# A change to a kernel

A Trainium2 kernel in raw Bass. Each change is traced through the code before it is run; then its result is given, and at the end why.

## The kernel

This version passes the check below. Parts that the changes do not touch are left out, as marked.

~~~python
import concourse.bass as bass
from concourse import mybir
from contextlib import ExitStack
P = 128
TILES = 8
W = 96
RING = 4
CB = 4
CH = CB * P
HT = 16
PAD_DST = 16384
PAD_LIMIT = 8192
EPS = 1e-5
def gnn_program(nc, x, src, dst, edge, W1, b1, W2, b2, W_msg, b_msg, W_upd, b_upd, gamma, beta, out):
    f32, i32, bf16 = mybir.dt.float32, mybir.dt.int32, mybir.dt.bfloat16
    ALU, ACT, AX = mybir.AluOpType, mybir.ActivationFunctionType, mybir.AxisListType
    N = x.shape[0]
    E = src.shape[0]
    SE = P * TILES
    NS = -(-E // (SE * RING)) * RING
    FULL = E // SE
    LAST = E - FULL * SE
    assert NS == FULL + 1 and LAST > 0 and NS <= P
    BODIES = NS // RING
    NCH = -(-N // CH)
    NB = NCH * CB
    NP = NB * P
    assert NCH >= 5 and NS == 2 * RING * NCH
# ... lines 29 to 39 stand in the diff
            return ctx.enter_context(nc.sbuf_tensor(name, shape, dt))
        def sem(name):
            return ctx.enter_context(nc.semaphore(name))
        w1 = sb("w1", [P, P])
        w2 = sb("w2", [P, P])
        w_node = sb("w_node", [P, 2 * P])
        w_edge = sb("w_edge", [P, P])
        w_mean = sb("w_mean", [P, P])
        b1_col = sb("b1_col", [P, 1])
        b2_bc = sb("b2_bc", [P, P])
        bmsg_bc = sb("bmsg_bc", [P, P])
        bupd_col = sb("bupd_col", [P, 1])
        gamma_bc = sb("gamma_bc", [P, P])
        beta_bc = sb("beta_bc", [P, P])
        ident = sb("ident", [P, P])
        ones = sb("ones", [P, P])
        zeros = sb("zeros", [P, CH])
# ... lines 57 to 63 left out
        eps_col = sb("eps_col", [P, 1])
# ... lines 65 to 75 left out
        x_sb = sb("x_sb", [P, NB, P])
        acc = sb("acc", [P, NP])
        dinv_bc = sb("dinv_bc", [P, NP])
        rc_bc = sb("rc_bc", [P, NP])
        node_u = sb("node_u", [P, NB, P])
        hT_all = node_u[:, :, :].rearrange("p b f -> p (b f)")
        hb_all = dinv_bc[:, :].rearrange("p (b f) -> p b f", f=P)
        count = sb("count", [P, NB])
        dinv = sb("dinv", [P, NB])
# ... lines 85 to 87 left out
        rstd = sb("rstd", [P, NB])
        nmr = sb("nmr", [P, NB])
        acc_bf = acc[:, :].bitcast(bf16)
        iota_hist = acc_bf[:, 0:P * HT].rearrange("p (v t) -> p v t", t=HT)
        oh_lo = acc_bf[:, P * HT:3 * P * HT].rearrange("p (h v t) -> p h v t", h=2, t=HT)
        oh_hi = acc_bf[:, 3 * P * HT:(3 * P + 2 * HI) * HT].rearrange("p (h v t) -> p h v t", h=2, t=HT)
        C = NS * TILES
        assert 4 * C <= NP
        dst_col, hi_i, lo_i = [dinv_bc[:, n * C:(n + 1) * C].bitcast(i32) for n in range(3)]
        hilo = dinv_bc[:, 3 * C:4 * C].bitcast(bf16)
# ... lines 98 to 103 left out
        edgeT = sb("edgeT", [P, 2, CH])
        oh = sb("oh", [P, TILES, W])
        z = sb("z", [P, 2, CH])
        st = sb("st", [P, 2, CH])
        hT = sb("hT", [P, 2, CH])
        y = sb("y", [P, 2, CH])
        stats = sb("stats", [P, 2, CB, 6])
        cmv = sb("cmv", [P, 2, CB, 2])
        cstd = sb("cstd", [P, 2, CB])
        crstd = sb("crstd", [P, 2, CB])
        cnmr = sb("cnmr", [P, 2, CB])
        banks = [ctx.enter_context(nc.psum_tensor(f"bank{i}", [P, 512], f32)) for i in range(8)]
# ... lines 116 to 134 left out
        s_u = sem("s_u")
        s_t1 = sem("s_t1")
        s_stored = sem("s_stored")
        s_selfT = sem("s_selfT")
        s_acc0 = sem("s_acc0")
        s_diag = sem("s_diag")
        s_dbc = sem("s_dbc")
        s_dbcc = sem("s_dbcc")
        s_xb = sem("s_xb")
# ... lines 144 to 149 left out
        s_z = sem("s_z")
        s_zr = sem("s_zr")
        s_zw = sem("s_zw")
        s_t = sem("s_t")
        s_c = {n: sem("s_c_" + n) for n in
               ("z", "tr", "zero", "x2", "bn", "std", "rstd", "h", "hT", "hTc", "hTa", "hw", "t3", "hb")}
# ... lines 156 to 173 left out
        s_own = sem("s_own")
# ... lines 175 to 180 left out
        s_d = {n: sem("s_d_" + n) for n in
               ("z", "mm", "u", "tr", "bn", "std", "rstd", "n", "g", "b", "fin")}
        s_started_act = sem("s_started_act")
        end_banks = [banks[7], banks[0]]
        block = ctx.enter_context(nc.Block())
        def bc_free(ap, n):
# ... lines 187 to 196 stand in the diff
            lags = [lag for lag, _ in steps]
            def turn(t):
                for lag, step in steps:
                    c = t - lag
                    if 0 <= c < NCH:
                        step(c, c, c % 2, c // 2)
            first = max(lags) + 2
            pairs = max(0, (NCH - first - peel) // 2)
            if pairs < 2:
                pairs = 0
            for t in range(first if pairs else NCH + max(lags)):
                turn(t)
            if pairs:
                with eng.Fori(1, pairs + 1) as i:
                    for b in range(2):
                        for lag, step in steps:
                            at = first - 2 + b - lag
                            step(2 * i + at, 2, at % 2, i + at // 2)
                for t in range(first + 2 * pairs, NCH + max(lags)):
                    turn(t)
# ... lines 217 to 251 stand in the diff
        N_BIASES = 6
        def from_psum(b):
            return [banks[b + h][:, :].rearrange("p (j s) -> p s j", s=P)[:, 0:NS, :] for h in range(2)]
        @block.sync
        def _(sp):
            sp.wait_ge(s_pad, 1)
            rows = FULL * SE
            sp.dma_start(dst_rows[0:FULL, :], dst[0:rows].rearrange("(s e) -> s e", e=SE)).then_inc(s_idx[0], 16)
            sp.dma_start(dst_rows[FULL:NS, SE - LAST:SE], dst[rows:E].rearrange("(s e) -> s e", s=1)).then_inc(s_idx[0], 16)
            sp.dma_start(src_rows[0:FULL, :], src[0:rows].rearrange("(s e) -> s e", e=SE)).then_inc(s_idx[1], 16)
            sp.dma_start(src_rows[FULL:NS, :], src[E - SE:E].rearrange("(s e) -> s e", s=1)).then_inc(s_idx[1], 16)
            sp.wait_ge(s_pad, 2)
            sp.dma_start(x_sb[:, 0:XB, :], x[0:XB * P, :].rearrange("(b p) f -> p b f", p=P)).then_inc(s_x, 16)
            sp.dma_start(x_sb[0:XR, XB, :], x[XB * P:N, :]).then_inc(s_x, 16)
            def load_edges(i, u, row, wait):
                if wait:
                    sp.wait_ge(s_eT, 2 * RING * i - 2 * RING + 2 * u + 2)
                sp.dma_start(edges[:, u, :, :].rearrange("p j f -> p (j f)"),
# ... lines 270 to 277 stand in the diff
                load_edges(0, u, slice(u * SE, (u + 1) * SE), False)
            with sp.Fori(1, BODIES - 1) as i:
                for u in range(RING):
                    load_edges(i, u, bass.ds(i * (RING * SE) + u * SE, SE), True)
            i = BODIES - 1
            for u in range(RING):
# ... lines 284 to 290 stand in the diff
            pool.memset(x_sb[:, XB:NB, :], 0.0).then_inc(s_pad, 1)
            pool.iota(iota_i[:, :], pattern=[[1, P]], base=0, channel_multiplier=0).then_inc(s_pool0, 1)
            pool.iota(window_i[:, :], pattern=[[W, NW]], base=0, channel_multiplier=0).then_inc(s_pool0, 1)
            pool.iota(least_i[:, :], pattern=[[0, 1]], base=-CH, channel_multiplier=CH // (2 * RING)).then_inc(s_pool0, 1)
# ... lines 295 to 299 left out
            pool.memset(zeros[:, :], 0.0).then_inc(s_pool0, 1)
            pool.memset(eps_col[:, :], EPS).then_inc(s_pool0, 1)
            next_supertile = counter(pool, s_started_pool)
            def gather_phase(ph):
                def body(i, first, last):
                    for u in range(RING):
# ... lines 306 to 312 stand in the diff
                                out=G[:, u, j, :], out_offset=None, in_=tables[ph % 2],
                                in_offset=bass.IndirectOffsetOnAxis(ap=idx_ring[:, u, j:j + 1], axis=0),
                            ).then_inc(s_g[u], 16)
                gather_loop(pool, body)
            for ph in range(3):
                gather_phase(ph)
        @block.scalar
        def _(act):
            for dram, tile in ((W1, w1[:, :]), (W2, w2[:, :]),
                               (W_msg[0:P, :], w_node[:, 0:P]), (W_upd[0:P, :], w_node[:, P:2 * P]),
                               (W_msg[P:2 * P, :], w_edge[:, :]), (W_upd[P:2 * P, :], w_mean[:, :])):
                act.dma_start(tile, dram).then_inc(s_loads, 16)
            for dram, tile in ((b1, b1_col), (b_upd, bupd_col)):
                act.dma_start(tile[:, :], dram.rearrange("(p o) -> p o", o=1)).then_inc(s_loads, 16)
            for dram, tile in ((b2, b2_bc), (b_msg, bmsg_bc), (gamma, gamma_bc), (beta, beta_bc)):
                act.dma_start(tile[:, :], dram.rearrange("(o f) -> o f", o=1).to_broadcast([P, P])).then_inc(s_loads, 16)
            act.wait_ge(s_idx[1], 32)
            act.activation(src_f, src_rows, ACT.Copy).then_inc(s_srcf, 1)
            act.wait_ge(s_idxT, 2)
            for b, ps in enumerate(from_psum(2)):
                last = act.activation(src_col[:, :, 4 * b:4 * b + 4], ps, ACT.Copy)
# ... lines 334 to 336 left out
            def first_mean(c, n, h, m):
                for k in range(CB):
                    last = act.activation(node_u[:, bass.ds(c * CB + k, 1), :], x_sb[:, bass.ds(c * CB + k, 1), :],
                                          ACT.Copy, scale=-1.0 / P,
                                          accum_out=neg_mean[:, bass.ds(c * CB + k, 1)])
                last.then_inc(s_mean, 1)
            def first_squares(c, n, h, m):
                act.wait_ge(s_mean, c + 1)
                for k in range(CB):
                    last = act.activation(rc_bc[:, bass.ds((c * CB + k) * P, P)], x_sb[:, c * CB + k, :], ACT.Square,
                                          bias=neg_mean[:, bass.ds(c * CB + k, 1)],
                                          accum_out=sq_sum[:, bass.ds(c * CB + k, 1)])
                last.then_inc(s_sq, 1)
            pipeline(act, (0, first_mean), (1, first_squares))
            act.wait_ge(s_sq, NCH)
            act.activation(rstd[:, :], sq_sum[:, :], ACT.Sqrt, scale=1.0 / P, bias=eps_col[:, 0:1]).then_inc(s_std, 1)
            act.wait_ge(s_rstd, 2)
            def first_h(c, n, h, m):
                if n >= 2:
                    act.wait_ge(s_hTp, c - 1)
                for k in range(CB):
                    last = act.activation(z[:, h, k * P:(k + 1) * P], x_sb[:, c * CB + k, :], ACT.Relu,
                                          scale=rstd[:, bass.ds(c * CB + k, 1)], bias=nmr[:, bass.ds(c * CB + k, 1)])
                last.then_inc(s_h, 1)
            def first_hT(c, n, h, m):
                act.wait_ge(s_hTp, c + 1)
                if n >= 2:
                    act.wait_ge(s_hw, c - 1)
# ... lines 365 to 371 stand in the diff
                    act.activation(dinv[:, :], count[:, :], ACT.Sqrt, bias=ones[:, 0:1]).then_inc(s_sdeg, 1)
            pipeline(act, (0, first_h), (1, degree_root), (1, first_hT), (2, first_hw), peel=1)
            def fill_indices(ph, i, u, first):
                if not (ph == 0 and first):
                    act.wait_ge(s_g[u], 16 * TILES * i + 16 * TILES * BODIES * ph)
                act.activation(idx_ring[:, u, :], src_col[:, RING * i + u, :], ACT.Copy).then_inc(s_idxr, 1)
            act.wait_ge(s_srccol, 1)
            for u in range(RING):
                fill_indices(0, 0, u, True)
            def copy_own(c, n, h, m):
# ... lines 382 to 396 stand in the diff
                if not last:
                    fill_indices(ph, i + 1, u, False)
                elif ph < 2:
                    fill_indices(ph + 1, 0, u, True)
            def gcn_phase(ph, *steps):
                def body(i, first, last):
                    for u in range(RING):
# ... lines 404 to 439 stand in the diff
                    n = 2 * RING * i + 2 * u + half
                    act.wait_ge(s_eT, n + 1)
                    if not first:
                        act.wait_ge(s_m, n - 1)
                    act.activation(edgeT[:, half], banks[half][:, :], ACT.Copy).then_inc(s_eTc, 1)
            copy_edges(0, 0, True)
            def message_body(i, first, last):
                for u in range(RING):
                    if not (last and u == RING - 1):
                        copy_edges(i if u < RING - 1 else i + 1, (u + 1) % RING, False)
                    for half in range(2):
                        act.wait_ge(s_msum, 2 * RING * i + 2 * u + half + 1)
# ... lines 452 to 478 stand in the diff
        @block.tensor
        def _(pe):
            pe.wait_ge(s_pool0, 8)
            pe.wait_ge(s_dve0, 1)
            for j in range(TILES):
                last = pe.transpose(banks[j // 4][:, (j % 4) * P:(j % 4) * P + NS],
# ... lines 485 to 488 left out
            for j in range(TILES):
                last = pe.transpose(banks[2 + j // 4][:, (j % 4) * P:(j % 4) * P + NS],
# ... lines 491 to 493 left out
            def hist(g, h, start, stop):
                pe.wait_ge(s_hist, g + 1)
                for t in range(HT):
                    last = pe.matmul(banks[7][:, 0:HI], oh_lo[:, h, :, t], oh_hi[:, h, :, t],
                                     start=start and t == 0, stop=stop and t == HT - 1)
                last.then_inc(s_histmm, 1)
            def first_tr(c, n, h, m):
# ... lines 501 to 505 left out
                for k in range(CB):
                    last = pe.transpose(banks[h][:, k * P:(k + 1) * P], z[:, h, k * P:(k + 1) * P], ident[:, :])
                last.then_inc(s_hTp, 1)
            def first_mm(c, n, h, m):
# ... lines 510 to 512 left out
                if n >= 2:
                    pe.wait_ge(s_u, c - 1)
                for k in range(CB):
                    last = pe.matmul(banks[2 + h][:, k * P:(k + 1) * P], hT[:, h, k * P:(k + 1) * P], w1[:, :],
# ... lines 517 to 520 left out
            with pe.Fori(1, LEAD) as i:
                hist(2 * i, 0, False, False)
                hist(2 * i + 1, 1, False, False)
            def beside(c, n, h, m):
                hist(2 * c + 2 * LEAD, 0, False, False)
                hist(2 * c + 2 * LEAD + 1, 1, False, n == NCH - 1)
                first_tr(c, n, h, m)
            pipeline(pe, (0, beside), (1, first_mm), peel=1)
            def own_rows(c, n, h, m):
                pe.wait_ge(s_own, c + 1)
                if n == 0:
                    pe.wait_ge(s_u, NCH)
                if n >= 2:
                    pe.wait_ge(s_acc0, c - 1)
                for k in range(CB):
                    last = pe.transpose(banks[h][:, k * P:(k + 1) * P], st[:, h, k * P:(k + 1) * P], ident[:, :])
                last.then_inc(s_selfT, 1)
            chunks(pe, own_rows)
            pe.wait_ge(s_span, 1)
            pe.transpose(banks[4][0:1, 0:NS], base_span[:, 0:1], ident[0:NS, 0:NS])
            pe.transpose(banks[4][0:1, P:P + NS], base_span[:, 1:2], ident[0:NS, 0:NS]).then_inc(s_base, 1)
            pe.wait_ge(s_flag, 1)
            pe.matmul(banks[5][0:NS, 0:1], ones[0:1, 0:NS], is_banded[0:1, 0:1], start=True, stop=True).then_inc(s_band, 1)
            pe.wait_ge(s_rel, 1)
            for j in range(TILES):
                last = pe.transpose(banks[4 + j // 4][:, (j % 4) * P:(j % 4) * P + NS],
# ... lines 547 to 549 left out
            def broadcasts(ph):
                def broadcast_rows(c, n, h, m):
                    pe.wait_ge(s_diag, ph * NCH + c + 1)
                    if ph or n >= 2:
                        pe.wait_ge(s_dbcc, ph * NCH + (c - 1 if n >= 2 else 0))
                    pe.matmul(banks[2 + h][:, :], ones[:, :], z[:, h], start=True, stop=True).then_inc(s_dbc, 1)
                chunks(pe, broadcast_rows)
# ... lines 557 to 561 left out
            def sum_supertile(u):
                next_supertile()
                with pe.Fori(0, nwin):
# ... lines 565 to 567 left out
                    for j in range(TILES):
                        last = pe.matmul(banks[6][:, 0:W], G[:, u, j, :], oh[:, j, :], start=j == 0, stop=j == TILES - 1)
                    last.then_inc(s_agg, 1)
            def gcn_phase(ph, *steps):
                def body(i, first, last):
                    for u in range(RING):
# ... lines 574 to 606 stand in the diff
            gcn_phase(1, third_tr, third_hT, third_mm)
            def transpose_edges(i, u, n):
                pe.wait_ge(s_e[u], 16 * i + 16)
                for half in range(2):
                    if n >= 1:
                        pe.wait_ge(s_eTc, 2 * RING * i + 2 * u + half - 1)
                    for k in range(4):
                        last = pe.transpose(banks[half][:, k * P:(k + 1) * P], edges[:, u, 4 * half + k, :], ident[:, :])
                    last.then_inc(s_eT, 1)
            def edge_products(i, u, n):
                for half in range(2):
                    m = 2 * RING * i + 2 * u + half
                    pe.wait_ge(s_eTc, m + 1)
                    if n >= 2:
                        pe.wait_ge(s_msum, m - 3)
                    for k in range(4):
# ... lines 623 to 630 stand in the diff
                for u in range(RING):
                    if not (last and u == RING - 1):
                        nxt = (i if u < RING - 1 else i + 1, (u + 1) % RING)
                        n = u + 1 if first else 9
                        transpose_edges(*nxt, n)
# ... lines 636 to 647 stand in the diff
            gather_loop(pe, message_body, nwin, (end_update, end_tr))
        @block.vector
        def _(dve):
            next_step = counter(dve, s_started_dve)
            dve.wait_ge(s_pool0, 3)
            dve.tensor_copy(iota_hist, bc_free(iota_i[:, :], HT))
# ... lines 654 to 671 left out
            def hist(g, h, wait):
                if wait:
                    dve.wait_ge(s_histmm, g - 1)
                dve.tensor_tensor(oh_lo[:, h], lo_col[:, bass.ds(g * HT, HT)].rearrange("p (o t) -> p o t", o=1).to_broadcast([P, P, HT]),
                                  iota_hist, ALU.is_equal)
                dve.tensor_tensor(oh_hi[:, h], hi_col[:, bass.ds(g * HT, HT)].rearrange("p (o t) -> p o t", o=1).to_broadcast([P, HI, HT]),
                                  iota_hist[:, 0:HI, :], ALU.is_equal).then_inc(s_hist, 1)
            hist(0, 0, False)
            hist(1, 1, False)
            with dve.Fori(1, LEAD) as i:
# ... lines 682 to 684 left out
            dve.reciprocal(rstd[:, :], rstd[:, :]).then_inc(s_rstd, 1)
            dve.wait_ge(s_rstd, 1)
            dve.tensor_tensor(nmr[:, :], neg_mean[:, :], rstd[:, :], ALU.mult).then_inc(s_rstd, 1)
            with dve.Fori(LEAD, GROUPS // 2) as i:
# ... lines 689 to 691 left out
            dve.tensor_copy(count[:, 0:HI], banks[7][:, 0:HI]).then_inc(s_degree, 1)
            dve.wait_ge(s_degree, 1)
            dve.wait_ge(s_sdeg, 1)
            dve.reciprocal(dinv[:, :], dinv[:, :]).then_inc(s_small, 1)
# ... lines 696 to 702 stand in the diff
            dve.tensor_reduce(base_span[:, 0:1], dst_f, AX.X, ALU.min).then_inc(s_red, 1)
            dve.wait_ge(s_srccol, 1)
            dve.scalar_tensor_tensor(src_f, dst_f, float(PAD_LIMIT), dst_f,
                                     ALU.is_lt, ALU.mult).then_inc(s_red, 1)
            dve.wait_ge(s_red, 2)
            dve.tensor_reduce(base_used[:, 0:1], src_f, AX.X, ALU.max).then_inc(s_red, 1)
            dve.tensor_scalar(early[:, :], base_span[:, 0:1], least_f[:, 0:1], float(PAD_LIMIT),
                              ALU.is_lt, ALU.mult).then_inc(s_red, 1)
            dve.wait_ge(s_red, 4)
            dve.tensor_tensor(base_used[:, 0:1], base_used[:, 0:1], early[:, 0:1], ALU.add).then_inc(s_red, 1)
# ... lines 713 to 717 left out
            dve.tensor_reduce(span_max[:, :], banks[4][0:1, P:P + NS], AX.X, ALU.max).then_inc(s_small, 1)
# ... lines 719 to 721 left out
            dve.tensor_scalar(nwin_f[:, :], is_banded[:, :], float(1 - NW), float(NW), ALU.mult, ALU.add).then_inc(s_small, 1)
            dve.tensor_scalar(base_row_f[:, :], banks[4][0:1, 0:NS], is_banded[0:1, 0:1], None, ALU.mult).then_inc(s_small, 1)
# ... lines 724 to 727 left out
            dve.tensor_tensor(base_used[:, :], banks[5][0:NS, 0:1], base_span[:, 0:1], ALU.mult).then_inc(s_red, 1)
# ... lines 729 to 734 left out
            def diagonals(ph, value):
                def diagonal(c, n, h, m):
                    if ph or n >= 2:
                        dve.wait_ge(s_dbc, ph * NCH + (c - 1 if n >= 2 else 0))
                    dve.tensor_tensor(q3(z[:, h]), bc_mid(ident[:, :], CB), bc_free(value[:, bass.ds(c * CB, CB)], P),
# ... lines 740 to 746 stand in the diff
            nwin = dve.value_load(nwin_i[0:1, 0:1], min_val=1, max_val=NW)
            done = dve.alloc_register("windows_dve")
            dve.reg_mov(done, 0)
            def sum_supertile(s):
                base = dve.value_load(base_row[0:1, bass.ds(s, 1)], min_val=0, max_val=N - 1)
                with dve.Fori(0, nwin) as k:
                    dve.reg_add(done, done, 1)
                    d = dve.snap(done)
                    dve.scalar_tensor_tensor(oh[:, :, :], rel_col[:, bass.ds(s, 1), :].rearrange("p s (j o) -> p (s j) o", o=1).to_broadcast([P, TILES, W]),
                                             window_off[:, bass.ds(k, 1)], bc_mid(iota_w[:, :], TILES),
                                             ALU.subtract, ALU.is_equal).then_inc(s_oh, 1)
                    start = nc.s_assert_within(base + k * W, 0, NP - W, skip_runtime_bounds_check_because="base is 0 where k is above 0")
                    dve.wait_ge(s_agg, d)
                    dve.tensor_tensor(acc[:, bass.ds(start, W)], acc[:, bass.ds(start, W)], banks[6][:, 0:W],
                                      ALU.add).then_inc(s_added, 1)
# ... lines 762 to 823 stand in the diff
                    for half in range(2):
                        dve.wait_ge(s_m, 2 * RING * i + 2 * u + half + 1)
# ... lines 826 to 848 stand in the diff
        "L1_gnn_W_msg", "L1_gnn_b_msg", "L1_gnn_W_upd", "L1_gnn_b_upd", "L1_gnn_gamma", "L1_gnn_beta"]
def kernel(**inputs):
    import numpy as _np
# ... lines 852 to 856 left out
    for name in _INS:
        a = _np.ascontiguousarray(inputs[name])
        arrays[f"in_{name}"] = a
        args.append(nc.dram_tensor(f"in_{name}", a.shape, _mybir.dt.from_np(a.dtype), kind="ExternalInput").ap())
    shape = inputs["x"].shape
    args.append(nc.dram_tensor("out_x", tuple(shape), _mybir.dt.float32, kind="ExternalOutput").ap())
# ... lines 863 to 865 left out
~~~

## The check

Each version is built for the chip and then run in the instruction-level simulator with its race detector on. The run must end, and the outputs must be finite and agree with the reference within bounds. A version can fail by a data race, a semaphore race, a deadlock, NaN or inf, wrong values, a read of memory that it has not written, or a refusal by the build. The simulator fills memory that was never written with NaN and refuses most reads of bytes that still belong to an earlier tile.

## Change 1, to the kernel above

~~~diff
--- before.py
+++ after.py
@@ -29,11 +29,14 @@
     XB = N // P
     XR = N - XB * P
     HI = -(-N // P)
+    HALF = (NCH - 2) * CB
+    TAIL = HI - (NCH - 1) * CB
+    UNITS = NCH + 1
     NW = -(-N // W)
     assert NW * W <= NP and N - 1 + W <= NP and N < PAD_LIMIT
     GROUPS = NS * TILES // HT
     assert GROUPS % 2 == 0 and GROUPS >= 6
-    tables = [nc.dram_tensor(f"table{n}", (NP, P), f32, kind="Internal").ap() for n in range(2)]
+    tables = [nc.dram_tensor(f"table{n}", (HI * P, P), f32, kind="Internal").ap() for n in range(2)]
     ctx = ExitStack()
     with ctx:
         def sb(name, shape, dt=f32):
@@ -187,10 +190,14 @@
             return ap.rearrange("p (k o) -> p k o", o=1).to_broadcast([ap.shape[0], ap.shape[1], n])
         def bc_mid(ap, k):
             return ap.rearrange("p (o n) -> p o n", o=1).to_broadcast([ap.shape[0], k, ap.shape[1]])
-        def cols(ap, c):
-            return ap[:, bass.ds(c * CH, CH)]
-        def blk(ap, c):
-            return ap[:, bass.ds(c * CB, CB)]
+        def node_cols(ap, b, blocks):
+            return ap[:, bass.ds(b * P, blocks * P)]
+        def node_blocks(ap, b, blocks):
+            return ap[:, bass.ds(b, blocks)]
+        def chunk_cols(ap, c):
+            return node_cols(ap, c * CB, CB)
+        def chunk_blocks(ap, c):
+            return node_blocks(ap, c * CB, CB)
         def q3(ap):
             return ap.rearrange("p (k f) -> p k f", f=P)
         def pipeline(eng, *steps, peel=0):
@@ -217,35 +224,38 @@
         def chunks(eng, step):
             pipeline(eng, (0, step))
         def gather_loop(eng, body, fast=None, steps=()):
-            def turn(j, first=False, last=False):
-                body(2 * j, first, False)
-                body(2 * j + 1, False, last)
-            turn(0, first=True)
+            def unit(n, b, blocks):
+                for step in steps:
+                    step(n, b, 0, blocks)
+            body(0, True, False)
+            body(1, False, False)
             if steps:
                 with eng.If(fast == 1):
                     with eng.Fori(1, NCH - 1) as j:
-                        turn(j)
-                        for step in steps:
-                            step(j - 1, 0, CB)
+                        body(2 * j, False, False)
+                        body(2 * j + 1, False, False)
+                        unit(j - 1, CB * j - CB, CB)
+                    body(BODIES - 2, False, False)
+                    unit(NCH - 2, HALF, CB // 2)
                 with eng.Else():
-                    with eng.Fori(1, NCH - 1) as j:
-                        turn(j)
+                    with eng.Fori(2, BODIES - 1) as i:
+                        body(i, False, False)
             else:
-                with eng.Fori(1, NCH - 1) as j:
-                    turn(j)
-            turn(NCH - 1, last=True)
+                with eng.Fori(2, BODIES - 1) as i:
+                    body(i, False, False)
+            body(BODIES - 1, False, True)
             if steps:
                 with eng.If(fast != 1):
-                    with eng.Fori(0, NCH - 2) as c:
-                        for step in steps:
-                            step(c, 0, CB)
+                    with eng.Fori(0, NCH - 2) as n:
+                        unit(n, CB * n, CB)
+                    unit(NCH - 2, HALF, CB // 2)
                 for step in steps:
-                    step(NCH - 2, 0, CB)
-                    step(NCH - 1, 1, HI - (NCH - 1) * CB)
+                    step(NCH - 1, HALF + CB // 2, 0, CB // 2)
+                    step(NCH, (NCH - 1) * CB, 1, TAIL)
         def counter(eng, started):
             return lambda: eng.sem_inc(started, 1)
-        def table_chunk(ph, c):
-            return tables[ph % 2][bass.ds(c * CH, CH), :].rearrange("(k p) f -> p k f", p=P)
+        def table_rows(ph, b, blocks):
+            return tables[ph % 2][bass.ds(b * P, blocks * P), :].rearrange("(k p) f -> p k f", p=P)
         LEAD = GROUPS // 2 - NCH
         assert LEAD >= 2
         N_WEIGHTS = 6
@@ -270,8 +280,9 @@
                              edge[row, :].rearrange("(p j) f -> p (j f)", p=P)).then_inc(s_e[u], 16)
             def store_scaled(c, n, h, m):
                 sp.wait_ge(s_t1, c + 1)
-                sp.dma_start(table_chunk(0, c), blk(node_u, c)).then_inc(s_stored, 16)
-            chunks(sp, store_scaled)
+                blocks = TAIL if n == NCH - 1 else CB
+                sp.dma_start(table_rows(0, c * CB, blocks), node_blocks(node_u, c * CB, blocks)).then_inc(s_stored, 16)
+            pipeline(sp, (0, store_scaled), peel=1)
             sp.wait_ge(s_relT, 1)
             sp.wait_ge(s_red, 6)
             for u in range(RING):
@@ -284,7 +295,7 @@
                 s = i * RING + u
                 row = min(s * SE, E - SE)
                 load_edges(i, u, slice(row, row + SE), True)
-            sp.wait_ge(s_stored, 16 * (4 * NCH - 1 + HI - (NCH - 1) * CB))
+            sp.wait_ge(s_stored, 16 * (NCH + 2 * UNITS + NCH + TAIL))
         @block.gpsimd
         def _(pool):
             pool.memset(dst_rows[:, :], PAD_DST).then_inc(s_pad, 1)
@@ -306,7 +317,7 @@
                         if not (ph == 0 and first):
                             pool.wait_ge(s_free, RING * i + (ph * NS + u - RING + 1))
                         pool.wait_ge(s_idxr, RING * i + (ph * NS + u + 1))
-                        pool.wait_ge(s_stored, 16 * NCH * (ph + 1))
+                        pool.wait_ge(s_stored, 16 * (NCH + UNITS * ph))
                         next_supertile()
                         for j in range(TILES):
                             pool.indirect_dma_start(
@@ -365,7 +376,7 @@
                 act.activation(hT[:, h], banks[h][:, :], ACT.Copy).then_inc(s_hTc, 1)
             def first_hw(c, n, h, m):
                 act.wait_ge(s_hw, c + 1)
-                act.activation(blk(node_u, c), q3(banks[2 + h][:, :]), ACT.Copy).then_inc(s_u, 1)
+                act.activation(chunk_blocks(node_u, c), q3(banks[2 + h][:, :]), ACT.Copy).then_inc(s_u, 1)
             def degree_root(c, n, h, m):
                 if n == NCH - 1:
                     act.wait_ge(s_degree, 1)
@@ -382,15 +393,15 @@
                 act.wait_ge(s_t1, c + 1)
                 if n >= 2:
                     act.wait_ge(s_selfT, c - 1)
-                act.activation(q3(st[:, h]), blk(node_u, c), ACT.Copy).then_inc(s_own, 1)
+                act.activation(q3(st[:, h]), chunk_blocks(node_u, c), ACT.Copy).then_inc(s_own, 1)
             def own_rows(c, n, h, m):
                 act.wait_ge(s_selfT, c + 1)
-                act.activation(cols(acc, c), banks[h][:, :], ACT.Copy).then_inc(s_acc0, 1)
+                act.activation(chunk_cols(acc, c), banks[h][:, :], ACT.Copy).then_inc(s_acc0, 1)
             pipeline(act, (0, copy_own), (2, own_rows))
             def broadcasts(ph, rows):
                 def broadcast_rows(c, n, h, m):
                     act.wait_ge(s_dbc, ph * NCH + c + 1)
-                    act.activation(cols(rows, c), banks[2 + h][:, :], ACT.Copy).then_inc(s_dbcc, 1)
+                    act.activation(chunk_cols(rows, c), banks[2 + h][:, :], ACT.Copy).then_inc(s_dbcc, 1)
                 chunks(act, broadcast_rows)
             broadcasts(0, dinv_bc)
             def next_indices(ph, i, u, last):
@@ -404,36 +415,36 @@
                         next_indices(ph, i, u, last)
                 gather_loop(act, body, nwin, steps)
             def store_table(ph, ready):
-                def store(c, h, blocks):
-                    act.wait_ge(ready, c + 1)
+                def store(n, b, h, blocks):
+                    act.wait_ge(ready, n + 1)
                     next_store()
-                    act.dma_start(table_chunk(ph, c), q3(st[:, h])).then_inc(s_stored, 16)
+                    act.dma_start(table_rows(ph, b, blocks), q3(st[:, h, 0:blocks * P])).then_inc(s_stored, 16)
                 return store
             act.wait_ge(s_small, 8)
             nwin = act.value_load(nwin_i[0:1, 0:1], min_val=1, max_val=NW)
             next_store = counter(act, s_started_act)
-            def second_z(c, h, blocks):
-                act.wait_ge(s_z, c + 1)
-                act.activation(z[:, h], z[:, h], ACT.Relu, bias=b1_col[:, 0:1]).then_inc(s_zr, 1)
-            def second_own(c, h, blocks):
-                act.wait_ge(s_selfT, NCH + c + 1)
-                act.activation(cols(acc, c), banks[2 + h][:, :], ACT.Copy).then_inc(s_acc0, 1)
+            def second_z(n, b, h, blocks):
+                act.wait_ge(s_z, n + 1)
+                act.activation(z[:, h, 0:blocks * P], z[:, h, 0:blocks * P], ACT.Relu, bias=b1_col[:, 0:1]).then_inc(s_zr, 1)
+            def second_own(n, b, h, blocks):
+                act.wait_ge(s_selfT, NCH + n + 1)
+                act.activation(node_cols(acc, b, blocks), banks[2 + h][:, 0:blocks * P], ACT.Copy).then_inc(s_acc0, 1)
             gcn_phase(0, second_z, store_table(1, s_t), second_own)
             broadcasts(1, rc_bc)
-            def third_std(c, h, blocks):
-                act.wait_ge(s_c["bn"], 2 * CB * c + 2 * CB)
+            def third_std(n, b, h, blocks):
+                act.wait_ge(s_c["bn"], 2 * b + 2 * blocks)
                 act.activation(cstd[:, h], cmv[:, h, :, 1], ACT.Sqrt, bias=eps_col[:, 0:1]).then_inc(s_c["std"], 1)
-            def third_h(c, h, blocks):
-                act.wait_ge(s_c["rstd"], 2 * c + 2)
-                for k in range(CB):
-                    last = act.activation(y[:, h, k * P:(k + 1) * P], x_sb[:, c * CB + k, :], ACT.Relu,
+            def third_h(n, b, h, blocks):
+                act.wait_ge(s_c["rstd"], 2 * n + 2)
+                for k in range(blocks):
+                    last = act.activation(y[:, h, k * P:(k + 1) * P], x_sb[:, b + k, :], ACT.Relu,
                                           scale=crstd[:, h, k:k + 1], bias=cnmr[:, h, k:k + 1])
                 last.then_inc(s_c["h"], 1)
-            def third_hT(c, h, blocks):
-                act.wait_ge(s_c["hT"], c + 1)
-                act.activation(hT[:, h], banks[2 + h][:, :], ACT.Copy).then_inc(s_c["hTc"], 1)
-            def third_keep(c, h, blocks):
-                act.activation(cols(hT_all, c), banks[2 + h][:, :], ACT.Copy).then_inc(s_c["hTa"], 1)
+            def third_hT(n, b, h, blocks):
+                act.wait_ge(s_c["hT"], n + 1)
+                act.activation(hT[:, h, 0:blocks * P], banks[2 + h][:, 0:blocks * P], ACT.Copy).then_inc(s_c["hTc"], 1)
+            def third_keep(n, b, h, blocks):
+                act.activation(node_cols(hT_all, b, blocks), banks[2 + h][:, 0:blocks * P], ACT.Copy).then_inc(s_c["hTa"], 1)
             gcn_phase(1, third_std, third_h, third_hT, third_keep, store_table(2, s_c["t3"]))
             def copy_edges(i, u, first):
                 for half in range(2):
@@ -452,27 +463,27 @@
                         act.activation(G[:, u, 4 * half:4 * half + 4, :], G[:, u, 4 * half:4 * half + 4, :],
                                        ACT.Relu).then_inc(s_msg, 1)
                     next_indices(2, i, u, last)
-            def end_update(c, h, blocks):
-                act.wait_ge(s_d["mm"], c + 1)
-                act.activation(hT[:, h], end_banks[h][:, :], ACT.Identity, bias=bupd_col[:, 0:1]).then_inc(s_d["u"], 1)
-            def end_std(c, h, blocks):
-                act.wait_ge(s_d["bn"], 2 * CB * c + 2 * blocks)
+            def end_update(n, b, h, blocks):
+                act.wait_ge(s_d["mm"], n + 1)
+                act.activation(hT[:, h, 0:blocks * P], end_banks[h][:, 0:blocks * P], ACT.Identity, bias=bupd_col[:, 0:1]).then_inc(s_d["u"], 1)
+            def end_std(n, b, h, blocks):
+                act.wait_ge(s_d["bn"], 2 * b + 2 * blocks)
                 act.activation(cstd[:, h, 0:blocks], cmv[:, h, 0:blocks, 1], ACT.Sqrt, bias=eps_col[:, 0:1]).then_inc(s_d["std"], 1)
-            def end_norm(c, h, blocks):
-                act.wait_ge(s_d["rstd"], 2 * c + 2)
+            def end_norm(n, b, h, blocks):
+                act.wait_ge(s_d["rstd"], 2 * n + 2)
                 for k in range(blocks):
                     last = act.activation(st[:, h, k * P:(k + 1) * P], end_banks[h][:, k * P:(k + 1) * P], ACT.Identity,
                                           scale=crstd[:, h, k:k + 1], bias=cnmr[:, h, k:k + 1])
                 last.then_inc(s_d["n"], 1)
-            def store_out(c, h, blocks):
-                act.wait_ge(s_d["fin"], c + 1)
+            def store_out(n, b, h, blocks):
+                act.wait_ge(s_d["fin"], n + 1)
                 next_store()
                 if h == 0:
-                    act.dma_start(out[bass.ds(c * CH, CH), :].rearrange("(k p) f -> p k f", p=P),
-                                  q3(y[:, h])).then_inc(s_stored, 16)
+                    act.dma_start(out[bass.ds(b * P, blocks * P), :].rearrange("(k p) f -> p k f", p=P),
+                                  q3(y[:, h, 0:blocks * P])).then_inc(s_stored, 16)
                 else:
                     for k in range(blocks):
-                        row = c * CH + k * P
+                        row = (b + k) * P
                         n = min(P, N - row)
                         act.dma_start(out[row:row + n, :], y[0:n, h, k * P:(k + 1) * P]).then_inc(s_stored, 16)
             gather_loop(act, message_body, nwin, (end_update, end_std, end_norm, store_out))
@@ -574,33 +585,33 @@
                         pe.wait_ge(s_g[u], 16 * TILES * i + 16 * TILES * (BODIES * ph + 1))
                         sum_supertile(u)
                 gather_loop(pe, body, nwin, steps)
-            def second_mm(c, h, blocks):
-                pe.wait_ge(s_zr, c + 1)
-                for k in range(CB):
+            def second_mm(n, b, h, blocks):
+                pe.wait_ge(s_zr, n + 1)
+                for k in range(blocks):
                     last = pe.matmul(banks[h][:, k * P:(k + 1) * P], z[:, h, k * P:(k + 1) * P], w2[:, :],
                                      start=True, stop=True)
                 last.then_inc(s_zw, 1)
-            def second_own(c, h, blocks):
-                pe.wait_ge(s_t, c + 1)
-                for k in range(CB):
+            def second_own(n, b, h, blocks):
+                pe.wait_ge(s_t, n + 1)
+                for k in range(blocks):
                     last = pe.transpose(banks[2 + h][:, k * P:(k + 1) * P], st[:, h, k * P:(k + 1) * P], ident[:, :])
                 last.then_inc(s_selfT, 1)
             gcn_phase(0, second_mm, second_own)
-            pe.wait_ge(s_acc0, 2 * NCH)
+            pe.wait_ge(s_acc0, NCH + UNITS)
             broadcasts(1)
-            def third_tr(c, h, blocks):
-                pe.wait_ge(s_c["z"], c + 1)
-                for k in range(CB):
+            def third_tr(n, b, h, blocks):
+                pe.wait_ge(s_c["z"], n + 1)
+                for k in range(blocks):
                     last = pe.transpose(banks[h][:, k * P:(k + 1) * P], z[:, h, k * P:(k + 1) * P], ident[:, :])
                 last.then_inc(s_c["tr"], 1)
-            def third_hT(c, h, blocks):
-                pe.wait_ge(s_c["h"], c + 1)
-                for k in range(CB):
+            def third_hT(n, b, h, blocks):
+                pe.wait_ge(s_c["h"], n + 1)
+                for k in range(blocks):
                     last = pe.transpose(banks[2 + h][:, k * P:(k + 1) * P], y[:, h, k * P:(k + 1) * P], ident[:, :])
                 last.then_inc(s_c["hT"], 1)
-            def third_mm(c, h, blocks):
-                pe.wait_ge(s_c["hTc"], c + 1)
-                for k in range(CB):
+            def third_mm(n, b, h, blocks):
+                pe.wait_ge(s_c["hTc"], n + 1)
+                for k in range(blocks):
                     last = pe.matmul(banks[4 + h][:, k * P:(k + 1) * P], hT[:, h, k * P:(k + 1) * P],
                                      w_node[:, 0:P], start=True, stop=True)
                 last.then_inc(s_c["hw"], 1)
@@ -623,8 +634,8 @@
                         last = pe.matmul(banks[2 + 2 * (u % 2) + half][:, k * P:(k + 1) * P],
                                          edgeT[:, half, k * P:(k + 1) * P], w_edge[:, :], start=True, stop=True)
                     last.then_inc(s_m, 1)
-            pe.wait_ge(s_c["t3"], NCH)
-            pe.wait_ge(s_c["hTa"], NCH)
+            pe.wait_ge(s_c["t3"], UNITS)
+            pe.wait_ge(s_c["hTa"], UNITS)
             transpose_edges(0, 0, 0)
             edge_products(0, 0, 0)
             def message_body(i, first, last):
@@ -636,12 +647,12 @@
                         edge_products(*nxt, n)
                     pe.wait_ge(s_msg, 2 * RING * i + 2 * u + 2)
                     sum_supertile(u)
-            def end_update(c, h, blocks):
-                pe.wait_ge(s_d["z"], c + 1)
-                pe.matmul(end_banks[h][:, :], w_node[:, P:2 * P], cols(hT_all, c), start=True, stop=False)
-                pe.matmul(end_banks[h][:, :], w_mean[:, :], z[:, h], start=False, stop=True).then_inc(s_d["mm"], 1)
-            def end_tr(c, h, blocks):
-                pe.wait_ge(s_d["u"], c + 1)
+            def end_update(n, b, h, blocks):
+                pe.wait_ge(s_d["z"], n + 1)
+                pe.matmul(end_banks[h][:, 0:blocks * P], w_node[:, P:2 * P], node_cols(hT_all, b, blocks), start=True, stop=False)
+                pe.matmul(end_banks[h][:, 0:blocks * P], w_mean[:, :], z[:, h, 0:blocks * P], start=False, stop=True).then_inc(s_d["mm"], 1)
+            def end_tr(n, b, h, blocks):
+                pe.wait_ge(s_d["u"], n + 1)
                 for k in range(blocks):
                     last = pe.transpose(end_banks[h][:, k * P:(k + 1) * P], hT[:, h, k * P:(k + 1) * P], ident[:, :])
                 last.then_inc(s_d["tr"], 1)
@@ -696,7 +707,7 @@
             dve.wait_ge(s_small, 1)
             def scale_rows(c, n, h, m):
                 dve.wait_ge(s_u, c + 1)
-                dve.tensor_tensor(blk(node_u, c), blk(node_u, c), bc_free(dinv[:, bass.ds(c * CB, CB)], P),
+                dve.tensor_tensor(chunk_blocks(node_u, c), chunk_blocks(node_u, c), bc_free(dinv[:, bass.ds(c * CB, CB)], P),
                                   ALU.mult).then_inc(s_t1, 1)
             chunks(dve, scale_rows)
             dve.tensor_single_scalar(rcount[:, :], count[:, :], 1.0, ALU.max).then_inc(s_small, 1)
@@ -740,7 +751,7 @@
                                       ALU.mult).then_inc(s_diag, 1)
                 chunks(dve, diagonal)
             def add_b2(c, n, h, m):
-                dve.tensor_tensor(blk(x_sb, c), blk(x_sb, c), bc_mid(b2_bc[:, :], CB), ALU.add).then_inc(s_xb, 1)
+                dve.tensor_tensor(chunk_blocks(x_sb, c), chunk_blocks(x_sb, c), bc_mid(b2_bc[:, :], CB), ALU.add).then_inc(s_xb, 1)
             diagonals(0, dinv)
             dve.wait_ge(s_small, 8)
             dve.wait_ge(s_relcol, 1)
@@ -762,62 +773,62 @@
                     dve.wait_ge(s_added, d)
                 dve.sem_inc(s_free, 1)
             def gcn_phase(ph, *steps):
-                dve.wait_ge(s_acc0, NCH * (ph + 1))
+                dve.wait_ge(s_acc0, NCH + UNITS * ph)
                 def body(i, first, last):
                     for u in range(RING):
                         sum_supertile(RING * i + u)
                 gather_loop(dve, body, nwin, steps)
-            def second_z(c, h, blocks):
-                dve.tensor_tensor(z[:, h], cols(acc, c), cols(dinv_bc, c), ALU.mult).then_inc(s_z, 1)
-            def second_table(c, h, blocks):
-                dve.wait_ge(s_zw, c + 1)
+            def second_z(n, b, h, blocks):
+                dve.tensor_tensor(z[:, h, 0:blocks * P], node_cols(acc, b, blocks), node_cols(dinv_bc, b, blocks), ALU.mult).then_inc(s_z, 1)
+            def second_table(n, b, h, blocks):
+                dve.wait_ge(s_zw, n + 1)
                 if h == 0:
-                    dve.wait_ge(s_stored, 16 * c + 16 * NCH)
-                    dve.wait_ge(s_selfT, c + NCH)
-                dve.tensor_tensor(q3(st[:, h]), q3(banks[h][:, :]), bc_free(dinv[:, bass.ds(c * CB, CB)], P),
+                    dve.wait_ge(s_stored, 16 * n + 16 * NCH)
+                    dve.wait_ge(s_selfT, n + NCH)
+                dve.tensor_tensor(q3(st[:, h, 0:blocks * P]), q3(banks[h][:, 0:blocks * P]), bc_free(dinv[:, bass.ds(b, blocks)], P),
                                   ALU.mult).then_inc(s_t, 1)
             dve.wait_ge(s_dbcc, NCH)
             gcn_phase(0, second_z, second_table)
             diagonals(1, rcount)
             chunks(dve, add_b2)
             dve.wait_ge(s_dbcc, 2 * NCH)
-            def norms(c, sems, rows, h, blocks):
+            def norms(b, sems, rows, h, blocks):
                 next_step()
                 for k in range(blocks):
                     dve.bn_stats(stats[:, h, k, :], rows(k)).then_inc(sems["bn"], 1)
-                dve.wait_ge(sems["bn"], 2 * CB * c + blocks)
+                dve.wait_ge(sems["bn"], 2 * b + blocks)
                 next_step()
                 for k in range(blocks):
                     dve.bn_aggr(cmv[:, h, k, :], stats[:, h, k, :]).then_inc(sems["bn"], 1)
-            def scales(c, sems, h, blocks):
-                dve.wait_ge(sems["std"], c + 1)
+            def scales(n, sems, h, blocks):
+                dve.wait_ge(sems["std"], n + 1)
                 dve.reciprocal(crstd[:, h, 0:blocks], cstd[:, h, 0:blocks]).then_inc(sems["rstd"], 1)
-                dve.wait_ge(sems["rstd"], 2 * c + 1)
+                dve.wait_ge(sems["rstd"], 2 * n + 1)
                 dve.scalar_tensor_tensor(cnmr[:, h, 0:blocks], cmv[:, h, 0:blocks, 0], -1.0, crstd[:, h, 0:blocks],
                                          ALU.mult, ALU.mult).then_inc(sems["rstd"], 1)
-            def third_z(c, h, blocks):
-                dve.tensor_tensor(z[:, h], cols(acc, c), cols(dinv_bc, c), ALU.mult).then_inc(s_c["z"], 1)
-            def third_x2(c, h, blocks):
-                dve.wait_ge(s_c["tr"], c + 1)
-                dve.tensor_tensor(blk(x_sb, c), q3(banks[h][:, :]), blk(x_sb, c), ALU.add).then_inc(s_c["x2"], 1)
-                dve.wait_ge(s_c["x2"], c + 1)
-                norms(c, s_c, lambda k: x_sb[:, c * CB + k, :], h, CB)
-            def third_scales(c, h, blocks):
-                scales(c, s_c, h, CB)
-            def third_kept(c, h, blocks):
-                dve.wait_ge(s_c["h"], c + 1)
-                dve.wait_ge(s_c["z"], c + 1)
+            def third_z(n, b, h, blocks):
+                dve.tensor_tensor(z[:, h, 0:blocks * P], node_cols(acc, b, blocks), node_cols(dinv_bc, b, blocks), ALU.mult).then_inc(s_c["z"], 1)
+            def third_x2(n, b, h, blocks):
+                dve.wait_ge(s_c["tr"], n + 1)
+                dve.tensor_tensor(node_blocks(x_sb, b, blocks), q3(banks[h][:, 0:blocks * P]), node_blocks(x_sb, b, blocks), ALU.add).then_inc(s_c["x2"], 1)
+                dve.wait_ge(s_c["x2"], n + 1)
+                norms(b, s_c, lambda k: x_sb[:, b + k, :], h, blocks)
+            def third_scales(n, b, h, blocks):
+                scales(n, s_c, h, blocks)
+            def third_kept(n, b, h, blocks):
+                dve.wait_ge(s_c["h"], n + 1)
+                dve.wait_ge(s_c["z"], n + 1)
                 next_step()
-                dve.tensor_copy(cols(acc, c), zeros[:, :]).then_inc(s_c["zero"], 1)
-                dve.tensor_tensor(blk(hb_all, c), q3(y[:, h]), bc_mid(beta_bc[:, :], CB), ALU.add).then_inc(s_c["hb"], 1)
-            def third_table(c, h, blocks):
-                dve.wait_ge(s_c["hw"], c + 1)
+                dve.tensor_copy(node_cols(acc, b, blocks), zeros[:, 0:blocks * P]).then_inc(s_c["zero"], 1)
+                dve.tensor_tensor(node_blocks(hb_all, b, blocks), q3(y[:, h, 0:blocks * P]), bc_mid(beta_bc[:, :], blocks), ALU.add).then_inc(s_c["hb"], 1)
+            def third_table(n, b, h, blocks):
+                dve.wait_ge(s_c["hw"], n + 1)
                 if h == 0:
-                    dve.wait_ge(s_stored, 16 * c + 2 * 16 * NCH)
-                dve.tensor_tensor(q3(st[:, h]), q3(banks[4 + h][:, :]), bc_mid(bmsg_bc[:, :], CB),
+                    dve.wait_ge(s_stored, 16 * n + 16 * (NCH + UNITS))
+                dve.tensor_tensor(q3(st[:, h, 0:blocks * P]), q3(banks[4 + h][:, 0:blocks * P]), bc_mid(bmsg_bc[:, :], blocks),
                                   ALU.add).then_inc(s_c["t3"], 1)
             gcn_phase(1, third_z, third_x2, third_scales, third_table, third_kept)
-            dve.wait_ge(s_c["zero"], NCH)
+            dve.wait_ge(s_c["zero"], UNITS)
             def message_body(i, first, last):
                 for u in range(RING):
                     dve.wait_ge(s_g[u], 16 * TILES * i + 16 * TILES * (2 * BODIES + 1))
@@ -826,23 +837,23 @@
                         rows = G[:, u, 4 * half:4 * half + 4, :]
                         dve.tensor_tensor(rows, q3(banks[2 + 2 * (u % 2) + half][:, :]), rows, ALU.add).then_inc(s_msum, 1)
                     sum_supertile(RING * i + u)
-            def end_z(c, h, blocks):
-                dve.tensor_tensor(z[:, h], cols(acc, c), cols(rc_bc, c), ALU.mult).then_inc(s_d["z"], 1)
-            def end_norms(c, h, blocks):
-                dve.wait_ge(s_d["tr"], c + 1)
-                norms(c, s_d, lambda k: end_banks[h][:, k * P:(k + 1) * P], h, blocks)
-            def end_scales(c, h, blocks):
-                scales(c, s_d, h, blocks)
-            def end_rows(c, h, blocks):
+            def end_z(n, b, h, blocks):
+                dve.tensor_tensor(z[:, h, 0:blocks * P], node_cols(acc, b, blocks), node_cols(rc_bc, b, blocks), ALU.mult).then_inc(s_d["z"], 1)
+            def end_norms(n, b, h, blocks):
+                dve.wait_ge(s_d["tr"], n + 1)
+                norms(b, s_d, lambda k: end_banks[h][:, k * P:(k + 1) * P], h, blocks)
+            def end_scales(n, b, h, blocks):
+                scales(n, s_d, h, blocks)
+            def end_rows(n, b, h, blocks):
                 rows, res = [q3(t[:, h, 0:blocks * P]) for t in (st, y)]
-                kept, old = [t[:, bass.ds(c * CB, blocks), :] for t in (hb_all, x_sb)]
-                dve.wait_ge(s_d["n"], c + 1)
+                kept, old = [node_blocks(t, b, blocks) for t in (hb_all, x_sb)]
+                dve.wait_ge(s_d["n"], n + 1)
                 if h == 0:
-                    dve.wait_ge(s_stored, 16 * c + 3 * 16 * NCH)
+                    dve.wait_ge(s_stored, 16 * n + 16 * (NCH + 2 * UNITS))
                 dve.tensor_tensor(rows, rows, bc_mid(gamma_bc[:, :], blocks), ALU.mult).then_inc(s_d["g"], 1)
-                dve.wait_ge(s_d["g"], c + 1)
+                dve.wait_ge(s_d["g"], n + 1)
                 dve.tensor_tensor(res, rows, kept, ALU.add).then_inc(s_d["b"], 1)
-                dve.wait_ge(s_d["b"], c + 1)
+                dve.wait_ge(s_d["b"], n + 1)
                 dve.scalar_tensor_tensor(res, res, 0.0, old, ALU.max, ALU.add).then_inc(s_d["fin"], 1)
             gather_loop(dve, message_body, nwin, (end_z, end_norms, end_scales, end_rows))
 _INS = ["x", "src", "dst", "edge_attr_128", "L0_gnn_W1", "L0_gnn_b1", "L0_gnn_W2", "L0_gnn_b2",
~~~

### Trace

1. The diff in order.
   - Constants: HALF=(NCH-2)*CB, TAIL=HI-(NCH-1)*CB, UNITS=NCH+1. The DRAM tables shrink from NP to HI*P rows.
   - Helpers: `node_cols`/`node_blocks` take a block start and a count.
   - `gather_loop`: steps now take (n, b, h, blocks). Chunk NCH-2 is split into two 2-block units, and the last unit covers TAIL blocks.
   - SP: `store_scaled` stores TAIL blocks last (peel=1), with a new final `s_stored` total.
   - Pool: new `s_stored` threshold.
   - ACT: second_*, third_*, end_* and the stores are cut to `blocks`; `third_std` changes only its wait.
   - PE: block loops, and waits on UNITS.
   - DVE: the same cuts on z, st, acc, x_sb, stats, cmv; thresholds on `s_stored`, `s_selfT`, `s_acc0`, `bn`, `zero`.

2. Body coverage, with NCH=5 and BODIES=10 (NS=8*NCH, RING=4). Bodies 0 and 1 come first. On the fast path, j=1..3 gives bodies 2..7, then `body(BODIES - 2)` is 8, then 9. The other path runs `Fori(2, BODIES - 1)`, bodies 2..8, then 9. Each body runs once on every engine, and the order is the same for Pool, which has no steps.

3. Unit coverage. Fast: n=0,1,2 at b=0,4,8 with 4 blocks; n=3 at b=12 with 2. Then n=4 at b=14 with 2 and n=5 at b=16 with TAIL, h=1. The other path gives the same list after body 9. There are six units, UNITS=6, ending at block HI.

4. Does the early half unit read acc columns that a later supertile still adds to? `least_i` is -512+64*s, and `early` adds PAD_LIMIT to any supertile whose base lies lower, which spoils the banded case. After body BODIES-2 the first remaining s is 8*NCH-4, so its base is at least 512*NCH-768 = 512*(NCH-2)+256. The half unit ends at (HALF+2)*128, the same column. The half-open ranges touch and do not overlap. For unit j-1 after body 2j+1, s>=8j+8 gives base>=512j, also the unit's end. This also covers `second_own` writing acc before the last body.

5. Tables. Rows written reach HI*P, and gathered source rows lie below N<=HI*P. In `store_scaled`, for NCH=5 `pairs` is 1, hence 0, and all turns unroll, so n==4 gets TAIL. With larger NCH, looped turns pass n=2, which is not NCH-1, and peel=1 keeps the last chunk outside the loop. There is still one DMA per chunk, NCH in all.

6. `s_stored`. Phase 0 needs 16*NCH. Table 1 adds UNITS stores, table 2 adds UNITS, and the output adds NCH stores at h=0 plus TAIL at h=1. Pool waits for 16*(NCH+UNITS*ph), and SP for 16*(NCH+2*UNITS+NCH+TAIL). All agree. `second_table` at n waits 16*n+16*NCH, every earlier store, so st[:,0] is free; `third_table` and `end_rows` use the matching bases. These DVE waits name all DMAs issued so far on `s_stored`, so a partial count cannot satisfy them.

7. Other counts. `s_acc0` reaches NCH+UNITS, awaited by PE and by DVE in phase 1. `s_selfT` at unit n waits n+NCH, which is NCH first-phase increments plus n. `bn` receives two increments per block: before unit n there are 2*b, so `2 * b + blocks` and `2 * b + 2 * blocks` are exact. At n=4 that gives 30 and 32. `s_c["t3"]`, `hTa` and `zero` each reach UNITS. No wait is unreachable.

8. Buffer reuse across two adjacent h=0 units (n=3 to n=4): z[:,0] is rewritten by DVE after its own `dve.wait_ge(s_zw, n + 1)` for the previous unit. In the third phase the DVE passed the waits for `tr`, `hw` and `h`. The pattern matches adjacent chunks and adds no new parity. `store_out` reassigns n only after its wait on n+1, so that wait has the right value.

9. Are all bytes that are still read at full width also written? `norms` in the third phase is now called with `blocks`, so `bn_aggr` writes `cmv[:, h, k, :]` only for k<blocks. The reader is `act.activation(cstd[:, h], cmv[:, h, :, 1], ACT.Sqrt, ...)`, which still reads all CB=4 entries. At n=3 and n=4, h=0: entries 2 and 3 hold values from n=0..2, so they are written and finite; `scales` then uses only 0:blocks.

10. At n=NCH, h=1, cmv[:,1] is touched for the first time. Phase 0 has no norms, and the first layer's statistics use neg_mean and sq_sum. Every earlier third unit passes h=0. The old code called `norms(..., h, CB)`, which filled all four entries; the new one fills TAIL. If TAIL<4, entries cmv[:,1,TAIL:4,1] have no writer before this Sqrt. `end_std` is sliced to 0:blocks, but `third_std` is not.

11. Is TAIL below 4? N is not printed. The assert N-1+W<=NP gives N<=NP-95. TAIL=4 needs N>NP-128, so only N in NP-127..NP-95 works, a narrow strip; any other N in the last chunk gives TAIL 1, 2 or 3. N=2400, for example, has NP=2560, HI=19, TAIL=3, and passes `NW * W <= NP` (25*96=2400). N=4000 would give TAIL=4. The shrinking of the tables to HI*P and the TAIL store only save work when HI<NB. No printed line initialises cmv; a left-out one could, but none printed points there.

12. Other full-width reads at h=1: `crstd` and `cnmr` in `third_h` loop over blocks; y, hT, banks and st are all sliced to blocks. acc columns above HI*P are no longer zeroed, but they hold finite earlier sums and feed no stored row. `end_update` multiplies only blocks*P columns of hT_all and z, all written.

13. Weighing. The half-unit split, the counts and the orders close. The surviving fault is `third_std` reading all four cmv entries at h=1 while only TAIL were written. For TAIL<4 it occurs on every schedule, in phase 1's last unit. The affected std entries are unused, so the output itself would stay finite; the first failure would be the read of never-written SBUF. The forecast is that read, with the reservation that a TAIL of 4 would make the version pass.

Verdict before the run: it reads memory that it has not written, or goes out of bounds (chance of passing: 23 in 100).

### Result

The version read memory that it had not written, or went out of bounds.

~~~text
RuntimeError: Attempt to read data for sbuf tensor cmv (id: 61) accessed memory that's partially uninitialized
~~~

## Trying a fix

Steps 9 and 10 found this fault. The message names `cmv`: in `third_std`, `cmv[:, h, :, 1]` spans CB entries, while `norms` fills only `blocks` of them. A repair must cut both operands to `0:blocks`, as `end_std` does; no other printed `cmv` read is wider.

~~~diff
--- before.py
+++ after.py
@@ -434,5 +434,5 @@
             def third_std(n, b, h, blocks):
                 act.wait_ge(s_c["bn"], 2 * b + 2 * blocks)
-                act.activation(cstd[:, h], cmv[:, h, :, 1], ACT.Sqrt, bias=eps_col[:, 0:1]).then_inc(s_c["std"], 1)
+                act.activation(cstd[:, h, 0:blocks], cmv[:, h, 0:blocks, 1], ACT.Sqrt, bias=eps_col[:, 0:1]).then_inc(s_c["std"], 1)
             def third_h(n, b, h, blocks):
                 act.wait_ge(s_c["rstd"], 2 * n + 2)
~~~

The square root now reads just the entries that `bn_aggr` wrote and that the wait on `2 * b + 2 * blocks` covers. `scales` and `third_h` use no others. No increment, wait or allocation moves, so no new count arises. The remaining risk is a fault after this point, in the last third-phase unit or the message phase, which the stopped run never reached; the matching slices and totals there make it small. Chance of passing: 88 in 100.

The patched version passed the check.

The run confirms that narrowing the square root's input and output to `0:blocks` clears the failure, and that no further one shows for these inputs; the patched version was not run on a chip. The patch cures the fault: the surplus read is gone. It adds no wait and keeps the half units and the cut tail. Cutting both operands is one repair, not the only one, so "must" above was too strong: a write of all of `cmv`, ordered before the third phase's units, would also leave no unwritten byte in that read.

## Why change 1 failed

The rule is the checker's: every byte that an activation such as this square root reads must have been written, even where the result is never used. Before the change, the argument `CB` in `norms(c, s_c, ..., h, CB)` protected the full-width read at h=1, and four-block units still protect it at h=0.

On a chip this would do no harm, by the code: the surplus roots land in `cstd` entries that `scales` (`0:blocks`) and `third_h` (`range(blocks)`) never use. Not run on a chip.

The trace in hindsight. The forecast was right, and by the real cause. Steps 9 and 10 decided it, and they hold. The counts of step 7 recheck: `bn` at n=4 is 30 and 32. Steps 10 and 11 rested partly on left-out lines, since an unseen initialisation of `cmv` was possible, and on an unprinted N. The failure and its one-line repair bear both out: part of `cmv` was unwritten, and TAIL was below 4. The patched version's pass also supports the counts and orders closed in steps 2 to 8, for the test's inputs. The trace named no second fault, and none showed.

To carry over. When a change narrows a producer to a tail's block count, check that each reader of that buffer is narrowed too, or that an earlier write covers the rest of what it reads, above all in the buffer half that only the tail ever writes.
